# A change to a kernel

A Trainium2 kernel in raw Bass. Each change is traced through the code before it is run; then its result is given, and at the end why.

## The inputs

From the reference program:

~~~python
kernel_name = 'mk_perceiver_d2_seqx_r4_f1c90a'
~~~

The reference program's inputs, by name, type and shape:

~~~text
x: float32 [8, 64, 512]
ctx_1024: float32 [8, 1601, 256]
mask_BxS2_bf1: bool [8, 1601]
L0_xattn_Wq: float32 [512, 512]
L0_xattn_bq: float32 [512]
L0_xattn_Wk: float32 [256, 512]
L0_xattn_bk: float32 [512]
L0_xattn_Wv: float32 [256, 512]
L0_xattn_bv: float32 [512]
L0_xattn_Wkv_dca: float32 [256, 1024]
L0_xattn_bkv_dca: float32 [1024]
L0_xattn_qn_w: float32 [32]
L0_xattn_qn_b: float32 [32]
L0_xattn_kn_w: float32 [32]
L0_xattn_kn_b: float32 [32]
L0_xattn_kn_dca_w: float32 [32]
L0_xattn_kn_dca_b: float32 [32]
L0_xattn_Wo: float32 [512, 512]
L0_xattn_bo: float32 [512]
L0_attn_W_Q: float32 [16, 128, 512]
L0_attn_W_K: float32 [16, 128, 512]
L0_attn_W_V: float32 [16, 128, 512]
L0_attn_W_O: float32 [16, 512, 128]
L0_ffn_gate_w: float32 [8, 512]
L0_ffn_w_up: float32 [1408, 512]
L0_ffn_w_gate: float32 [1408, 512]
L0_ffn_w_down: float32 [512, 1408]
L0_ffn_up_A: float32 [8, 16, 512]
L0_ffn_up_B: float32 [8, 1408, 16]
L0_ffn_gate_A: float32 [8, 16, 512]
L0_ffn_gate_B: float32 [8, 1408, 16]
L0_ffn_down_A: float32 [8, 16, 1408]
L0_ffn_down_B: float32 [8, 512, 16]
L1_xattn_Wq: float32 [512, 2048]
L1_xattn_Wk: float32 [256, 1024]
L1_xattn_Wv: float32 [256, 1024]
L1_xattn_Wo: float32 [2048, 512]
L1_attn_w_qkv: float32 [2560, 512]
L1_attn_w_o: float32 [512, 2048]
L1_ffn_w_up: float32 [1024, 512]
L1_ffn_w_down: float32 [512, 1024]
~~~

## The kernel

This version passes the check below. Parts that the changes do not touch are left out, as marked.

~~~python
from contextlib import ExitStack
import numpy as np
import concourse.bass as bass
import concourse.mybir as mybir
F32 = mybir.dt.float32
F32R = mybir.dt.float32r
BF16 = mybir.dt.bfloat16
U8 = mybir.dt.uint8
U32 = mybir.dt.uint32
ALU = mybir.AluOpType
ACT = mybir.ActivationFunctionType
AX = mybir.AxisListType
P = 128
B, S, D = 8, 64, 512
T = B * S // P
DC = D // P
KEYS, DKV = 1601, 256
CC = DKV // P
BANK = 512
FULL = KEYS // P
# ... lines 21 to 32 left out
    def sb(self, name, shape, dt=F32):
        return self.stack.enter_context(self.nc.sbuf_tensor(f"{self.name}_{name}", shape, dt))
    def psum(self):
        return self.stack.enter_context(self.nc.psum_tensor(f"{self.name}_ps", [P, 8, BANK], F32))
    def sem(self, name):
        Stage.held.append(self.nc.alloc_semaphore(f"{self.name}_{name}"))
        return Stage.held[-1]
class Bank:
    def __init__(self, st, ps, index, uses):
        self.at, self.uses = ps[:, index, :], uses
        self.full, self.free = st.sem(f"full{index}"), st.sem(f"free{index}")
    def wait_free(self, pe, step, use):
        pe.wait_ge(self.free, self.uses * step + use + 1)
        return self.at
    def wait_full(self, eng, step, use):
        eng.wait_ge(self.full, self.uses * step + use + 1)
        return self.at
    def wait_copied(self, eng, step, use):
        eng.wait_ge(self.free, self.uses * step + use + 2)
class Schedule:
    def __init__(self, steps):
        self.steps, self.part, self.place, self.counts = steps, None, {}, {}
    def begin(self, part):
        self.part = part
    def add(self, name, bank):
        n = self.counts.setdefault((self.part, bank), 0)
        self.place[self.part, name] = (bank, n)
        self.counts[self.part, bank] = n + 1
    def find(self, part, step, name):
        bank, n = self.place[part, name]
        if part != "prologue":
            n = n + self.counts.get(("prologue", bank), 0) + self.counts.get(("body", bank), 0) * step
        return bank, n
def split(v, hi, lo, exact):
    return v.tensor_tensor(lo, exact, hi.bitcast(F32), ALU.subtract)
def matmul3(pe, out, lhs, rhs, start, stop, **kw):
    pe.matmul(out, lhs[0], rhs[0], start=start, stop=False, **kw)
    pe.matmul(out, lhs[0], rhs[1], start=False, stop=False, **kw)
    return pe.matmul(out, lhs[1], rhs[0], start=False, stop=stop, **kw)
class Link:
    def __init__(self, st, name):
        self.sem, self.n = st.sem(name), 0
# ... lines 75 to 79 left out
    def __init__(self, st, c, ps, banks=(0, 1), transposed=True):
        self.c, self.ps, self.banks, self.transposed = c, ps, banks, transposed
# ... lines 82 to 125 left out
        loaded = st.sem("loaded")
        with nc.Block() as block:
            @block.sync
            def _(sp):
                sp.dma_start(c.X[:, :, :], x.rearrange("b s d -> (b s) d").rearrange("(t p) d -> p t d", p=P)
                             ).then_inc(loaded, 16)
                sp.dma_start(c.ident[:, :], c.tables["identity"]).then_inc(loaded, 16)
                sp.wait_ge(loaded, 32)
            @block.vector
            def _(v):
                v.memset(c.minus_half[:, :], -0.5)
# ... lines 137 to 141 left out
            def _(sp):
                sp.dma_start(out.rearrange("b s d -> (b s) d").rearrange("(t p) d -> p t d", p=P), c.X[:, :, :]
                             ).then_inc(stored, 16)
                sp.wait_ge(stored, 16)
class SmallSoftmax:
    def __init__(self, st, scale, mask, groups=T, keys=P):
# ... lines 148 to 161 left out
    def vector_before_exp(self, v, bank, par, n, released=None):
        L = self.logits[par]
# ... lines 164 to 178 left out
    def vector_after_exp(self, v, par, n):
        R = self.probs[par]
# ... lines 181 to 197 left out
        ps = st.psum()
# ... lines 199 to 209 left out
        exact = st.sb("exact", [P, CC, 2, 2, 8 * HD0])
# ... lines 211 to 260 left out
                def load(sem, lst, dst, src):
                    sp.dma_start(dst, src).then_inc(sem, 16)
                    lst.append(1)
# ... lines 264 to 503 left out
        cols = lambda kt: slice(kt * P, kt * P + size(kt))
# ... lines 505 to 508 left out
        def window(text):
            return [(w[0], int(w[1:])) for w in text.split()]
# ... lines 511 to 538 left out
        sched = Schedule(B - 1)
        for part in ("prologue", "body", "last"):
# ... lines 541 to 556 left out
        full = [st.sem(f"full{i}") for i in range(8)]
        free = [st.sem(f"free{i}") for i in range(8)]
        v_free = st.sem("v_free")
        def wait_free(pe, part, b, name):
            bank, n = sched.find(part, b, name)
            pe.wait_ge(free[bank], n + 1)
            return ps[:, bank, :], full[bank]
        def wait_full(eng, part, b, name):
            bank, n = sched.find(part, b, name)
            eng.wait_ge(full[bank], n + 1)
            return ps[:, bank, :], free[bank]
        def wait_copied(eng, part, b, name):
            bank, n = sched.find(part, b, name)
            eng.wait_ge(free[bank], n + 2)
# ... lines 571 to 581 left out
        apart = st.sem("apart")
        def steps(eng, body):
            body("prologue", 0)
            with eng.Fori(0, B - 1) as b:
                body("body", b)
            body("last", B - 1)
# ... lines 588 to 590 left out
                def load(row):
                    sp.dma_start(y[:, 0:FULL, :], row[0:FULL * P].rearrange("(t p) n -> p t n", p=P)
                                 ).then_inc(y_loaded, 16)
                    sp.dma_start(y[0:TAIL0, FULL, :], row[FULL * P:MAIN0]).then_inc(y_loaded, 16)
# ... lines 595 to 821 left out
def x0_output(nc, c, d, outer, ps, ctxT):
    with Stage(nc, "x0c") as st:
        wo = st.sb("wo", [P, HG0, D])
        bo = st.sb("bo", [P, D])
        loaded, projected, biased = st.sem("loaded"), st.sem("projected"), st.sem("biased")
        with nc.Block() as block:
            @block.sync
            def _(sp):
                sp.dma_start(wo[:, :, :], d["L0_xattn_Wo"].rearrange("(g p) n -> p g n", p=P)).then_inc(loaded, 16)
                sp.dma_start(bo[:, :], d["L0_xattn_bo"].rearrange("(a n) -> a n", a=1).partition_broadcast(P)
                             ).then_inc(loaded, 16)
            @block.tensor
            def _(pe):
                pe.wait_ge(loaded, 32)
                for t in range(T):
                    for g in range(HG0):
                        mm = pe.matmul(ps[:, t, :], ctxT[:, g, t * P:(t + 1) * P], wo[:, g, :],
                                       start=(g == 0), stop=(g == HG0 - 1))
                    mm.then_inc(projected, 1)
# ... lines 841 to 849 left out
HA, HDA = 16, 128
def self_attention_0(nc, c, d):
    with Stage(nc, "a0") as st:
        ps = st.psum()
        wn = [[st.sb(f"wn{u}{k}", [P, D]) for k in range(3)] for u in range(2)]
        won = [st.sb(f"won{u}", [P, DC, P]) for u in range(2)]
        split_pair = lambda name, shape: [st.sb(f"{name}{i}", shape, F32R) for i in ("hi", "lo")]
        wT = [[split_pair(f"wT{u}{k}", [P, DC * P]) for k in range(2)] for u in range(2)]
        wvT = [st.sb(f"wvT{u}", [P, DC * P]) for u in range(2)]
        woT = [split_pair(f"woT{u}", [P, D]) for u in range(2)]
        xT = split_pair("xT", [P, DC, B * S])
        zT = [split_pair(f"zT{u}", [P, B * S]) for u in range(2)]
        zeros = st.sb("zeros", [P, P], F32R)
# ... lines 863 to 870 left out
        x_hi, x_done = st.sem("x_hi"), st.sem("x_done")
# ... lines 872 to 876 left out
        full = [st.sem(f"full{i}") for i in range(4)]
        free = [st.sem(f"free{i}") for i in range(4)]
        sources = (d["L0_attn_W_Q"], d["L0_attn_W_K"], d["L0_attn_W_V"])
        def window(h, text):
            return [(h + {"W": 1, "N": -1, "F": -1, "V": -1, "O": -2}.get(w[0], 0), w[0], int(w[1:] or 0))
                    for w in text.split()]
        FULL_WINDOW = "W0 P0 N W1 P1 O W2 P2 G F S V"
        STEPS = HA // 2 - 2
        def plan(part):
            if part == "prologue":
                return ([(0, "W", k) for k in range(3)] + window(0, "W0 P0 W1 P1 W2 P2 G S")
                        + window(1, "W0 P0 N W1 P1 W2 P2 G F S V"))
            if part == "body":
                return window(0, FULL_WINDOW) + window(1, FULL_WINDOW)
            return window(0, FULL_WINDOW) + window(1, "P0 N P1 O P2 G F S V") + window(2, "N O F V") + window(3, "O")
        sched = Schedule(STEPS)
        for part in ("prologue", "body", "last"):
            sched.begin(part)
            fill = 0
# ... lines 896 to 899 left out
        def wait_free(pe, part, i, name):
            bank, n = sched.find(part, i, name)
            pe.wait_ge(free[bank], n + 1)
            return ps[:, bank, :], full[bank]
        def wait_full(eng, part, i, name):
            bank, n = sched.find(part, i, name)
            eng.wait_ge(full[bank], n + 1)
            return ps[:, bank, :], free[bank]
        def wait_copied(eng, part, i, name):
            bank, n = sched.find(part, i, name)
            eng.wait_ge(free[bank], n + 2)
        def steps(eng, body):
            body("prologue", 0, 0)
            with eng.Fori(0, STEPS) as i:
                body("body", i, 2 * i + 2)
            body("last", STEPS, HA - 2)
        with nc.Block() as block:
            @block.sync
            def _(sp):
                def load_qkv(u, h):
                    for k, w in enumerate(sources):
                        sp.dma_start(wn[u][k][:, :], w[h].rearrange("a e d -> (a e) d")).then_inc(wn_loaded[u], 16)
# ... lines 922 to 936 left out
            def _(g):
                ln.gpsimd(g)
            @block.tensor
            def _(pe):
# ... lines 941 to 944 left out
                pe.wait_ge(x_done, T)
                pe.wait_ge(zeroed, 1)
                for t in range(T):
                    pe.matmul(ps[:, 4 + t, :], zeros[:, :], xT[0][:, 0, :], start=True, stop=False,
                              skip_group_check=True)
                def body(part, i, first):
                    for off, op, k in plan(part):
                        u, h = off % 2, first + off
                        nth = (i if part != "prologue" else -1) + (1 + off // 2)
                        if op in "WGPSFV":
                            out, done = wait_free(pe, part, i, (off, op, k))
                        if op == "W" and k == 0:
                            pe.wait_ge(wn_loaded[u], 48 * nth + 48)
                        if op == "G":
                            pe.wait_ge(won_loaded[u], 16 * nth + 16)
# ... lines 960 to 1008 left out
            def _(act):
                ln.scalar(act)
                for t in range(T):
                    act.wait_ge(ln.xT_done, t + 1)
                    act.activation(xT[0][:, :, t * P:(t + 1) * P], c.xT[:, :, t * P:(t + 1) * P], ACT.Copy
                                   ).then_inc(x_hi, 1)
                def body(part, i, first):
                    for off, op, k in plan(part):
# ... lines 1017 to 1025 left out
                        elif op == "W":
                            act.activation(wT[u][k][0][:, :], src, ACT.Copy).then_inc(wT_hi, 1)
# ... lines 1028 to 1041 left out
            def _(v):
                for sem in free:
                    v.sem_inc(sem, 1)
                v.memset(zeros[:, :].bitcast(F32), 0.0).then_inc(zeroed, 1)
                ln.vector(v)
                for t in range(T):
                    v.wait_ge(x_hi, t + 1)
                    rows = slice(t * P, (t + 1) * P)
                    split(v, xT[0][:, :, rows], xT[1][:, :, rows], c.xT[:, :, rows]).then_inc(x_done, 1)
                v.wait_ge(mask_loaded, 16)
                def body(part, i, first):
                    for off, op, k in plan(part):
                        u, h = off % 2, first + off
                        if op in "WGV":
# ... lines 1056 to 1064 left out
                            split(v, hi[:, :], lo[:, :], src).then_inc(done, 1)
# ... lines 1066 to 1076 left out
E, R, HF = 8, 16, 1408
HT = HF // P
ALPHA = 2.0
def expert_ffn(nc, c, d):
    with Stage(nc, "ff") as st:
        ps = st.psum()
        cb = [st.sb(f"cb{s}", [P, B * S]) for s in range(2)]
        mk = [st.sb(f"mk{s}", [P, B * S]) for s in range(2)]
        a0 = [st.sb(f"a0{k}", [P, B * S]) for k in range(2)]
        ad = [st.sb(f"ad{k}", [P, B * S]) for k in range(2)]
# ... lines 1087 to 1089 left out
def ffn_routing(nc, c, d, ps, cb, mk, a0, ad, bdT):
    with Stage(nc, "fr") as st:
# ... lines 1092 to 1107 left out
        loaded, loaded_b = st.sem("loaded"), st.sem("loaded_b")
# ... lines 1109 to 1116 left out
        with nc.Block() as block:
            @block.sync
            def _(sp):
                for dst, src in ((gw[:, :], d["L0_ffn_gate_w"]), (pick[:, :, :], c.tables["pick"]), (expert[:, :], c.tables["expert"]),
                                 (an[0][:, :], d["L0_ffn_up_A"].rearrange("e r d -> (e r) d")),
                                 (an[1][:, :], d["L0_ffn_gate_A"].rearrange("e r d -> (e r) d"))):
                    sp.dma_start(dst, src).then_inc(loaded, 16)
# ... lines 1124 to 1128 left out
            def _(g):
                ln.gpsimd(g)
            @block.tensor
            def _(pe):
                pe.wait_ge(loaded, 80)
                for j in range(DC):
                    mm = pe.transpose(ps[:, 2, j * E:(j + 1) * E], gw[:, j * P:(j + 1) * P], c.ident[0:E, 0:E])
                mm.then_inc(gw_flipped, 1)
                for k in range(2):
                    for j in range(DC):
                        mm = pe.transpose(ps[:, 3 + k, j * P:(j + 1) * P], an[k][:, j * P:(j + 1) * P], c.ident[:, :])
                    mm.then_inc(an_flipped, 1)
                pe.wait_ge(loaded_b, 64)
                for j in range(DC):
                    mm = pe.transpose(ps[:, 5, j * P:(j + 1) * P], bdn[:, j, :], c.ident[:, :])
# ... lines 1144 to 1147 left out
                for t in range(T):
                    for j in range(DC):
                        mm = pe.matmul(ps[:, 6, t * E:(t + 1) * E], c.xT[:, j, t * P:(t + 1) * P], gwT[:, j, :],
# ... lines 1151 to 1153 left out
                for k in range(2):
                    for j in range(DC):
                        mm = pe.matmul(ps[:, 3 + k, :], aT[k][:, j, :], c.xT[:, j, :], start=(j == 0), stop=(j == DC - 1))
                    mm.then_inc(a_ready, 1)
                pe.wait_ge(pairs_ready, 2)
                for k in range(2):
                    mm = pe.transpose(ps[0:8, 7, k * P:(k + 1) * P], pair[:, k, :, :].rearrange("p t s -> p (t s)"),
                                      c.ident[:, :])
# ... lines 1162 to 1173 left out
            def _(act):
                act.wait_ge(gw_flipped, 1)
                act.activation(gwT[:, :, :], ps[:, 2, 0:DC * E].rearrange("p (j e) -> p j e", j=DC), ACT.Copy
# ... lines 1177 to 1187 left out
            def _(v):
                ln.vector(v)
                v.wait_ge(logits_ready, 1)
                vec(v, v.tensor_copy(logits[:, :, :].rearrange("p t e -> p (t e)"), ps[:, 6, 0:T * E]))
                for t in range(T):
                    ins = v.max(top[:, t, :], logits[:, t, :])
                vec(v, ins)
                for t in range(T):
                    ins = v.max_index(where[:, t, :], top[:, t, :], logits[:, t, :])
                vec(v, ins)
# ... lines 1198 to 1200 left out
                v.tensor_copy(pairT[:, :, :].rearrange("p k n -> p (k n)"), ps[0:8, 7, 0:2 * P]).then_inc(gates_ready, 1)
                v.wait_ge(gates_ready, 1)
                gates = pairT[:, 0, :].rearrange("p (b s) -> p b s", s=S)
                vec(v, v.tensor_reduce(gmax[:, :], gates, AX.X, ALU.max))
                v.tensor_tensor(gates, gates, spread(gmax[:, :], S), ALU.subtract).then_inc(exp_in, 1)
                v.wait_ge(exp_out, 1)
                vec(v, v.tensor_reduce(gsum[:, :], gates, AX.X, ALU.add))
                vec(v, v.reciprocal(gsum[:, :], gsum[:, :]))
                v.tensor_tensor(gates, gates, spread(gsum[:, :], S), ALU.mult).then_inc(gates_ready, 1)
                v.wait_ge(loaded, 80)
                for s in range(2):
                    v.wait_ge(spread_ready, s + 1)
                    ins = v.tensor_scalar(mk[s][:, :], ps[:, (2, 5)[s], :], expert[:, :], ALPHA, ALU.is_equal, ALU.mult)
                vec(v, ins)
                v.wait_ge(a_ready, 2)
                for k in range(2):
                    v.tensor_tensor(a0[k][:, :], ps[:, 3 + k, :], mk[0][:, :], ALU.mult)
                    ins = v.tensor_tensor(a1[k][:, :], ps[:, 3 + k, :], mk[1][:, :], ALU.mult)
                vec(v, ins)
                for k in range(2):
                    v.tensor_tensor(ad[k][:, :], a1[k][:, :], a0[k][:, :], ALU.subtract)
                for s in range(2):
                    v.wait_ge(spread_ready, s + 3)
# ... lines 1224 to 1349 stand in the diff
                ins.then_inc(zeroed, 1)
                v.wait_ge(zeroed, 2)
                v.tensor_tensor(low[0][:, :], low[0][:, :], low[1][:, :], ALU.add).then_inc(low_done, 1)
                for t in range(T):
                    v.wait_ge(projected, t + 1)
                    v.tensor_tensor(c.X[:, t, :], c.X[:, t, :], ps[:, (2, 3, 6, 7)[t], :], ALU.add)
H1, HD1, KV1 = 16, 128, 8
PAIRS1 = H1 // 2
SCALE1 = HD1 ** -0.5
TAIL1 = KEYS - FULL * P
def cross_attention_1(nc, c, d):
    with Stage(nc, "x1") as st:
        ps = st.psum()
        qz = st.sb("qz", [P, H1, B * S])
        wkT = st.sb("wkT", [P, KV1, CC * P])
        y = st.sb("y", [P, KT, DKV])
        mask8 = st.sb("mask8", [P, KEYS], U8)
        y_loaded, mask_loaded = st.sem("y_loaded"), st.sem("mask_loaded")
        def load_context(sp, row):
            sp.dma_start(y[:, 0:FULL, :], row[0:FULL * P].rearrange("(t p) n -> p t n", p=P)).then_inc(y_loaded, 16)
            sp.dma_start(y[0:TAIL1, FULL, :], row[FULL * P:KEYS]).then_inc(y_loaded, 16)
        x1_queries(nc, c, d, ps, qz, wkT, mask8, load_context, mask_loaded)
        x1_attention(nc, c, d, ps, qz, wkT, y, mask8, load_context, y_loaded, mask_loaded)
        x1_output(nc, c, d, ps, qz)
def x1_queries(nc, c, d, ps, qz, wkT, mask8, load_context, mask_loaded):
    with Stage(nc, "x1a") as st:
# ... lines 1376 to 1379 left out
        flips = [Bank(st, ps, 2 + i, 0) for i in range(2)]
        q_banks = [Bank(st, ps, 4 + i, 0) for i in range(2)]
        with nc.Block() as block:
            @block.sync
            def _(sp):
                sp.dma_start(wk[:, :, :], d["L1_xattn_Wk"].rearrange("(c p) n -> p c n", p=P)).then_inc(wk_loaded, 16)
                for j in range(DC):
                    sp.dma_start(wq[:, j, :], d["L1_xattn_Wq"][j * P:(j + 1) * P, :]).then_inc(wq_loaded, 16)
                load_context(sp, d["ctx_1024"][0])
                sp.dma_start(mask8[:, :], d["mask_BxS2_bf1"][0:1, :].partition_broadcast(P)).then_inc(mask_loaded, 16)
            @block.gpsimd
            def _(g):
                ln.gpsimd(g)
            @block.tensor
            def _(pe):
                pe.wait_ge(wk_loaded, 16)
                for f in range(KV1 // 2):
                    out = flips[f % 2].wait_free(pe, 0, f // 2)
                    for m in range(2):
                        for k in range(CC):
                            mm = pe.transpose(out[:, (2 * m + k) * P:(2 * m + k + 1) * P],
                                              wk[:, k, (2 * f + m) * P:(2 * f + m + 1) * P], c.ident[:, :])
                    mm.then_inc(flips[f % 2].full, 1)
# ... lines 1403 to 1405 left out
                for h in range(H1):
                    out = q_banks[h % 2].wait_free(pe, 0, h // 2)
                    for j in range(DC):
                        mm = pe.matmul(out, wq[:, j, h * P:(h + 1) * P], c.xT[:, j, :],
                                       start=(j == 0), stop=(j == DC - 1))
                    mm.then_inc(q_banks[h % 2].full, 1)
            @block.scalar
            def _(act):
                for bank in (*flips, *q_banks):
                    act.sem_inc(bank.free, 1)
                for f in range(KV1 // 2):
                    src = flips[f % 2].wait_full(act, 0, f // 2)
                    act.activation(wkT[:, 2 * f:2 * f + 2, :].rearrange("p m n -> p (m n)"), src, ACT.Copy
                                   ).then_inc(flips[f % 2].free, 1)
                ln.scalar(act)
                for h in range(H1):
                    src = q_banks[h % 2].wait_full(act, 0, h // 2)
                    act.activation(qz[:, h, :], src, ACT.Copy).then_inc(q_banks[h % 2].free, 1)
            @block.vector
            def _(v):
                ln.vector(v)
def x1_attention(nc, c, d, ps, qz, wkT, y, mask8, load_context, y_loaded, mask_loaded):
    with Stage(nc, "x1b") as st:
# ... lines 1429 to 1432 left out
        rows_sb = [st.sb(f"rows{u}", [P, KEYS]) for u in range(4)]
# ... lines 1434 to 1439 left out
        py = st.sb("py", [P, CC, 2 * P])
# ... lines 1441 to 1444 left out
        cols = lambda kt: slice(kt * P, kt * P + size(kt))
        quads = [(0, 4), (4, 4), (8, 4), (FULL, 1)]
        pieces = [(k, 4 * j, 4) for k in range(CC) for j in range(3)] + [(None, FULL, 1)]
        def window(text):
            return [(w[0], tuple(int(x) for x in w[1:])) for w in text.split()]
# ... lines 1450 to 1468 left out
        def plan(part, b):
            if part == "prologue":
                return pieces_of(0, 0, FIRST)
            last = part == "last"
# ... lines 1473 to 1476 left out
        sched = Schedule(B - 1)
        for part in ("prologue", "body", "last"):
# ... lines 1479 to 1489 left out
        full = [st.sem(f"full{i}") for i in range(8)]
        free = [st.sem(f"free{i}") for i in range(8)]
        def wait_free(pe, part, b, name):
            bank, n = sched.find(part, b, name)
            pe.wait_ge(free[bank], n + 1)
            return ps[:, bank, :], full[bank]
        def wait_full(eng, part, b, name):
            bank, n = sched.find(part, b, name)
            eng.wait_ge(full[bank], n + 1)
            return ps[:, bank, :], free[bank]
        def wait_copied(eng, part, b, name):
            bank, n = sched.find(part, b, name)
            eng.wait_ge(free[bank], n + 2)
# ... lines 1503 to 1510 left out
        apart = st.sem("apart")
        NY, NQ = len(pieces), 4
        def y_piece(k):
            ch, t0, n = pieces[k]
# ... lines 1515 to 1524 left out
        def steps(eng, body):
            body("prologue", 0)
            with eng.Fori(0, B - 1) as b:
                body("body", b)
            body("last", B - 1)
        with nc.Block() as block:
            @block.sync
            def _(sp):
                sp.dma_start(wv, d["L1_xattn_Wv"].rearrange("(c p) n -> p c n", p=P)).then_inc(wv_loaded, 16)
                with sp.Fori(0, B - 1) as b:
                    sp.wait_ge(mask_done, b + 1)
                    sp.sem_inc(apart, 1)
# ... lines 1537 to 1540 left out
                    sp.sem_inc(apart, 1)
                    load_context(sp, d["ctx_1024"][bass.ds(b + 1, 1)].rearrange("a k n -> (a k) n"))
            @block.tensor
            def _(pe):
                pe.wait_ge(wv_loaded, 16)
                pe.wait_ge(padded, 2)
                def body(part, b):
                    for seq, g, op, k in plan(part, b):
                        if op == "Y":
                            ch, t0, n = pieces[k[0]]
# ... lines 1551 to 1553 left out
                            pe.sem_inc(apart, 1)
# ... lines 1555 to 1583 left out
                        if op == "F":
# ... lines 1585 to 1589 left out
                            pe.sem_inc(apart, 1)
# ... lines 1591 to 1594 left out
                        if op == "P":
                            ch, q = k
# ... lines 1597 to 1607 left out
                            if k == (CC - 1, 3):
                                mm.then_inc(full[7], 1)
# ... lines 1610 to 1620 left out
            def _(g_):
                def body(part, b):
                    for seq, g, op, k in plan(part, b):
                        if op == "V":
                            g_.wait_ge(yv_hi, 2 * seq + 2)
                            g_.sem_inc(apart, 1)
                            for exact, hi, lo in yv_parts:
                                split(g_, hi, lo, exact).then_inc(yv_done, 1)
                steps(g_, body)
            @block.vector
            def _(v):
# ... lines 1632 to 1635 left out
                def body(part, b):
                    for seq, g, op, k in plan(part, b):
                        if op == "M":
                            v.wait_ge(mask_loaded, 16 * seq + 16)
                            v.tensor_scalar(mask, mask8[:, :], 1.0, BIG, ALU.subtract, ALU.mult).then_inc(mask_done, 1)
                        if op in "YQ":
# ... lines 1642 to 1645 left out
                            else:
                                hi, lo = q_piece(k[0])
                            v.wait_ge(y_hi, y_count(part, seq, op, k))
                            split(v, hi, lo, src).then_inc(done, 1)
                            v.sem_inc(apart, 1)
                            wait_copied(v, part, b, (op, None, k))
                            v.sem_inc(yT_done, 1)
                        if op == "S":
# ... lines 1654 to 1657 left out
                            if g == 0 and k == (0, 0):
                                v.sem_inc(apart, 1)
# ... lines 1660 to 1685 left out
                        if op == "F":
# ... lines 1687 to 1691 left out
                            hi, lo = (a[0:m, t0:t0 + n, u * P:(u + 1) * P] for a in pT)
# ... lines 1693 to 1695 left out
            def _(act):
                def body(part, b):
                    for seq, g, op, k in plan(part, b):
                        if op in "YQ":
# ... lines 1700 to 1703 left out
                            else:
                                hi, _lo = q_piece(k[0])
# ... lines 1706 to 1735 left out
def x1_output(nc, c, d, ps, zT):
    with Stage(nc, "x1c") as st:
        wo = st.sb("wo", [P, H1, D])
        loaded, projected = [st.sem(f"loaded{i}") for i in range(4)], st.sem("projected")
        with nc.Block() as block:
            @block.sync
            def _(sp):
                for h in range(0, H1, 4):
                    sp.dma_start(wo[:, h:h + 4, :], d["L1_xattn_Wo"][h * P:(h + 4) * P, :].rearrange("(h p) n -> p h n", p=P)
                                 ).then_inc(loaded[h // 4], 16)
# ... lines 1746 to 1756 left out
            def _(v):
                for t in range(T):
                    v.wait_ge(projected, t + 1)
                    v.tensor_tensor(c.X[:, t, :], c.X[:, t, :], ps[:, t, :], ALU.add)
HR, KVR, HDR = 32, 4, 64
PAIRSR = HR // KVR // 2
def self_attention_1(nc, c, d):
    with Stage(nc, "a1") as st:
        ps = st.psum()
        split_pair = lambda name, shape: [st.sb(f"{name}{i}", shape, F32R) for i in ("hi", "lo")]
        wn = [st.sb(f"wn{u}", [P, D]) for u in range(2)]
        won = [st.sb(f"won{u}", [P, DC, P]) for u in range(2)]
        wkvn = [st.sb(f"wkvn{k}", [HDR, D]) for k in range(2)]
        wT = [split_pair(f"wT{u}", [P, DC * P]) for u in range(2)]
# ... lines 1771 to 1773 left out
        xT = split_pair("xT", [P, DC, B * S])
        zT = [split_pair(f"zT{u}", [P, B * S]) for u in range(2)]
        zeros = st.sb("zeros", [P, P], F32R)
# ... lines 1777 to 1791 left out
        x_hi, x_done = st.sem("x_hi"), st.sem("x_done")
# ... lines 1793 to 1800 left out
        apart = st.sem("apart")
        projected = st.sem("projected")
        full = [st.sem(f"full{i}") for i in range(4)]
        free = [st.sem(f"free{i}") for i in range(4)]
        def window(off, text):
            return [(off + {"W": 1, "A": 1, "N": -1, "F": -1, "V": -1, "O": -2}.get(w[0], 0), w[0], int(w[1:] or 0))
                    for w in text.split()]
# ... lines 1808 to 1811 left out
        STEPS = KVR - 1
# ... lines 1813 to 1822 left out
        sched = Schedule(STEPS)
        for part in ("prologue", "body", "last"):
# ... lines 1825 to 1830 left out
        def wait_free(pe, part, i, name):
            bank, n = sched.find(part, i, name)
            pe.wait_ge(free[bank], n + 1)
            return ps[:, bank, :], full[bank]
        def wait_full(eng, part, i, name):
            bank, n = sched.find(part, i, name)
            eng.wait_ge(full[bank], n + 1)
            return ps[:, bank, :], free[bank]
        def wait_copied(eng, part, i, name):
            bank, n = sched.find(part, i, name)
            eng.wait_ge(free[bank], n + 2)
# ... lines 1842 to 1845 left out
        def steps(eng, body):
            body("prologue", 0, -2)
            with eng.Fori(0, STEPS) as i:
                body("body", i, PAIRSR * i + 2)
            body("last", STEPS, PAIRS - 2)
# ... lines 1851 to 1863 left out
                def reload(u, m):
                    sp.wait_ge(wT_done, m - 1)
                    sp.sem_inc(apart, 1)
                    load_query(u, m)
                    sp.wait_ge(wo_done, m - 1)
                    sp.sem_inc(apart, 1)
                    load_out(u, m)
# ... lines 1871 to 2093 left out
HI = 1024
# ... lines 2095 to 2097 left out
def ternary_ffn(nc, c, d):
    with Stage(nc, "tf") as st:
        ps = st.psum()
        wn = [st.sb(f"wn{k}", [P, 4096]) for k in range(2)]
        low = st.sb("low", [P, 4096], BF16)
        wq = [st.sb(f"wq{k}", [P, 4096], BF16) for k in range(2)]
        wT = [st.sb("wupT", [P, 4, HI], BF16), st.sb("wdownT", [P, 8, D], BF16)]
# ... lines 2105 to 2117 left out
        loaded, tables = [st.sem(f"loaded{k}") for k in range(2)], st.sem("tables")
# ... lines 2119 to 2127 left out
        W, Y = ps[:, 2:4, :], ps[:, 6:8, :]
# ... lines 2129 to 2131 left out
            def _(sp):
                sp.dma_start(hada[:, :], c.tables["hadamard"]).then_inc(tables, 16)
                sp.dma_start(wn[0][:, :].rearrange("p (t n) -> p t n", n=D), d["L1_ffn_w_up"].rearrange("(t p) n -> p t n", p=P)
                             ).then_inc(loaded[0], 16)
                sp.dma_start(wn[1][:, :].rearrange("p (t n) -> p t n", n=HI), d["L1_ffn_w_down"].rearrange("(t p) n -> p t n", p=P)
                             ).then_inc(loaded[1], 16)
            @block.gpsimd
            def _(g):
                ln.gpsimd(g)
# ... lines 2141 to 2316 left out
        first = m % HDR < HDR // 2
# ... lines 2318 to 2325 left out
        self.xn = sb("xn", [P, T, D])
        self.xT = sb("xT", [P, DC, B * S])
        self.ident = sb("ident", [P, P])
# ... lines 2329 to 2360 left out
~~~

## The check

Each version is built for the chip and then run in the instruction-level simulator with its race detector on. The run must end, and the outputs must be finite and agree with the reference within bounds. A version can fail by a data race, a semaphore race, a deadlock, NaN or inf, wrong values, a read of memory that it has not written, or a refusal by the build. The simulator fills memory that was never written with NaN and refuses most reads of bytes that still belong to an earlier tile.

## Change 1, to the kernel above

~~~diff
--- before.py
+++ after.py
@@ -1224,126 +1224,240 @@
                     v.tensor_copy(cb[s][:, :], ps[:, s, :])
 def ffn_hidden(nc, c, d, ps, cb, mk, a0, ad, bdT):
     with Stage(nc, "fh") as st:
-        wn = [st.sb(f"wn{k}", [P, D]) for k in range(2)]
-        bn = [st.sb(f"bn{k}", [P, P]) for k in range(2)]
-        wdn = st.sb("wdn", [P, DC, P])
-        adn = st.sb("adn", [P, P])
-        wT = [st.sb(f"wT{k}", [P, DC, P]) for k in range(2)]
-        bT = [st.sb(f"bT{k}", [P, P]) for k in range(2)]
-        adT = st.sb("adT", [P, P])
-        wdT = st.sb("wdT", [P, HT, D])
-        silu = [st.sb(f"silu{s}", [P, B * S]) for s in range(2)]
-        prod = [st.sb(f"prod{s}", [P, B * S]) for s in range(2)]
-        ch = [st.sb(f"ch{s}", [P, B * S]) for s in range(2)]
-        mixed = st.sb("mixed", [P, HT, B * S])
+        split_pair = lambda name, shape: [st.sb(f"{name}{i}", shape, F32R) for i in ("hi", "lo")]
+        wn = [[st.sb(f"wn{u}{k}", [P, D]) for k in range(2)] for u in range(2)]
+        bn = [[st.sb(f"bn{u}{k}", [P, P]) for k in range(2)] for u in range(2)]
+        adn = [st.sb(f"adn{u}", [P, P]) for u in range(2)]
+        wdn = [st.sb(f"wdn{u}", [P, DC, P]) for u in range(2)]
+        wT = [[split_pair(f"wT{u}{k}", [P, D]) for k in range(2)] for u in range(2)]
+        bT = [split_pair(f"bT{u}", [P, 2 * P]) for u in range(2)]
+        adT = [st.sb(f"adT{u}", [P, P]) for u in range(2)]
+        wdT = split_pair("wdT", [P, HT, D])
+        xT = split_pair("xT", [P, DC, B * S])
+        low_in = [[split_pair(f"in{s}{k}", [P, B * S]) for k in range(2)] for s in range(2)]
+        silu, prod = [c.xn[:, s, :] for s in range(2)], [c.xn[:, 2 + s, :] for s in range(2)]
+        ch = [[c.xT[:, 2 * u + s, :] for s in range(2)] for u in range(2)]
+        both = [st.sb(f"both{u}", [P, B * S]) for u in range(2)]
+        mixed = split_pair("mixed", [P, HT, B * S])
         low = [st.sb(f"low{s}", [P, B * S]) for s in range(2)]
-        flips = [Bank(st, ps, i, 2) for i in range(2)]
-        loaded = st.sem("loaded")
+        zeros = st.sb("zeros", [P, P])
+        loaded = [st.sem(f"loaded{u}") for u in range(2)]
+        loaded_d = [st.sem(f"loaded_d{u}") for u in range(2)]
+        x_hi, x_done = st.sem("x_hi"), st.sem("x_done")
+        w_hi, w_done = st.sem("w_hi"), st.sem("w_done")
+        wd_hi, wd_done = st.sem("wd_hi"), st.sem("wd_done")
         u_ready, g_ready = st.sem("u_ready"), st.sem("g_ready")
         silu_done, prod_done = st.sem("silu_done"), st.sem("prod_done")
-        ch_done, mixed_done = st.sem("ch_done"), st.sem("mixed_done")
+        ch_done, both_done, mixed_hi, mixed_done = st.sem("ch_done"), st.sem("both_done"), st.sem("mixed_hi"), st.sem("mixed_done")
         low_ready = st.sem("low_ready")
         low_done = st.sem("low_done")
         projected = st.sem("projected")
-        zeros = st.sb("zeros", [P, B * S])
         zeroed = st.sem("zeroed")
+        apart = st.sem("apart")
+        FLIP_BANKS = (0, 1, 6, 7)
+        full = {b: st.sem(f"full{b}") for b in FLIP_BANKS}
+        free = {b: st.sem(f"free{b}") for b in FLIP_BANKS}
         U, G, LOW = ps[:, 2, :], ps[:, 3, :], (ps[:, 4, :], ps[:, 5, :])
+        def window(off, text):
+            return [(off + {"W": 1, "w": 1, "L": 1, "l": 1, "A": -1}.get(w[0], 0), w[0], int(w[1:] or 0))
+                    for w in text.split()]
+        TILE = "U0 G0 W0 W1 U1 G1 w0 w1 A0 A1 L l D d"
+        STEPS = (HT - 3) // 2
+        assert HT == 2 * STEPS + 3
+        def plan(part):
+            if part == "prologue":
+                return window(0, "W0 w0 W1 w1 L l") + window(1, "U0 G0 W0 W1 U1 G1 w0 w1 L l D d")
+            if part == "body":
+                return window(0, TILE) + window(1, TILE)
+            return window(0, TILE) + window(1, "U0 G0 U1 G1 D d A0 A1") + window(2, "A0 A1")
+        sched = Schedule(STEPS)
+        for part in ("prologue", "body", "last"):
+            sched.begin(part)
+            fill = 0
+            for off, op, k in plan(part):
+                if op in "WLD":
+                    sched.add((off, op, k), FLIP_BANKS[fill % 4])
+                    fill += 1
+        def wait_free(pe, part, i, name):
+            bank, n = sched.find(part, i, name)
+            pe.wait_ge(free[bank], n + 1)
+            return ps[:, bank, :], full[bank]
+        def wait_full(eng, part, i, name):
+            bank, n = sched.find(part, i, name)
+            eng.wait_ge(full[bank], n + 1)
+            return ps[:, bank, :], free[bank]
+        def wait_copied(eng, part, i, name):
+            bank, n = sched.find(part, i, name)
+            eng.wait_ge(free[bank], n + 2)
+        def steps(eng, body):
+            body("prologue", 0, -1)
+            with eng.Fori(0, STEPS) as i:
+                body("body", i, 2 * i + 1)
+            body("last", STEPS, HT - 2)
+        def nth_of_parity(part, i, off):
+            return (i if part != "prologue" else -1) + (off + 1) // 2
         with nc.Block() as block:
             @block.sync
             def _(sp):
-                with sp.Fori(0, HT) as i:
-                    flips[0].wait_free(sp, i, 0)
-                    flips[1].wait_free(sp, i, 0)
-                    rows = bass.ds(i * P, P)
+                def load(u, m):
+                    rows = bass.ds(m * P, P)
                     for k, w in enumerate((d["L0_ffn_w_up"], d["L0_ffn_w_gate"])):
-                        sp.dma_start(wn[k][:, :], w[rows, :]).then_inc(loaded, 16)
-                    sp.dma_start(wdn[:, :, :], d["L0_ffn_w_down"][:, rows].rearrange("(t p) h -> p t h", p=P)).then_inc(loaded, 16)
-                    sp.dma_start(adn[:, :], d["L0_ffn_down_A"][:, :, rows].rearrange("e r h -> (e r) h")).then_inc(loaded, 16)
+                        sp.dma_start(wn[u][k][:, :], w[rows, :]).then_inc(loaded[u], 16)
+                    sp.dma_start(adn[u][:, :], d["L0_ffn_down_A"][:, :, rows].rearrange("e r h -> (e r) h")).then_inc(loaded[u], 16)
                     for k, w in enumerate((d["L0_ffn_up_B"], d["L0_ffn_gate_B"])):
-                        sp.dma_start(bn[k][:, :].rearrange("p (e r) -> p e r", e=E),
-                                     w[:, rows, :].rearrange("e p r -> p e r")).then_inc(loaded, 16)
+                        sp.dma_start(bn[u][k][:, :].rearrange("p (e r) -> p e r", e=E),
+                                     w[:, rows, :].rearrange("e p r -> p e r")).then_inc(loaded[u], 16)
+                def load_down(u, m):
+                    sp.dma_start(wdn[u][:, :, :], d["L0_ffn_w_down"][:, bass.ds(m * P, P)].rearrange("(t p) h -> p t h", p=P)
+                                 ).then_inc(loaded_d[u], 16)
+                def reload(u, m):
+                    sp.wait_ge(w_done, 3 * m - 3)
+                    sp.sem_inc(apart, 1)
+                    load(u, m)
+                    sp.wait_ge(wd_done, m - 1)
+                    sp.sem_inc(apart, 1)
+                    load_down(u, m)
+                for u in range(2):
+                    load(u, u)
+                    load_down(u, u)
+                with sp.Fori(0, STEPS) as i:
+                    for u in range(2):
+                        reload(u, 2 * i + (u + 2))
+                reload(0, HT - 1)
             @block.tensor
             def _(pe):
                 pe.wait_ge(zeroed, 1)
                 for s in range(2):
-                    pe.matmul(LOW[s], zeros[:, 0:P], zeros[:, :], start=True, stop=True)
-                with pe.Fori(0, HT) as i:
-                    pe.wait_ge(loaded, 96 * i + 96)
-                    for f in range(4):
-                        out = flips[f % 2].wait_free(pe, i, f // 2)
-                        if f < 2:
-                            srcs = [wn[f][:, j * P:(j + 1) * P] for j in range(DC)]
-                        elif f == 2:
-                            srcs = [bn[0][:, :], bn[1][:, :], adn[:, :]]
-                        else:
-                            srcs = [wdn[:, j, :] for j in range(DC)]
-                        for j, src in enumerate(srcs):
-                            mm = pe.transpose(out[:, j * P:(j + 1) * P], src, c.ident[:, :])
-                        mm.then_inc(flips[f % 2].full, 1)
-                    for k, (bank, ready) in enumerate(((U, u_ready), (G, g_ready))):
-                        flips[k].wait_copied(pe, i, 0)
-                        pe.wait_ge(silu_done if k == 0 else prod_done, 2 * i + 2)
-                        for j in range(DC):
-                            pe.matmul(bank, wT[k][:, j, :], c.xT[:, j, :], start=(j == 0), stop=False,
-                                      skip_group_check=True)
-                        if k == 0:
-                            flips[0].wait_copied(pe, i, 1)
-                        pe.matmul(bank, bT[k][:, :], a0[k][:, :], start=False, stop=True, skip_group_check=True
-                                  ).then_inc(ready, 1)
-                    for k, (bank, ready, read) in enumerate(((U, u_ready, silu_done), (G, g_ready, prod_done))):
-                        pe.wait_ge(read, 2 * i + 3)
-                        pe.matmul(bank, bT[k][:, :], ad[k][:, :], start=False, stop=True, skip_group_check=True
-                                  ).then_inc(ready, 1)
-                    for s in range(2):
-                        pe.wait_ge(ch_done, 2 * i + s + 1)
-                        pe.matmul(LOW[s], adT[:, :], ch[s][:, :], start=False, stop=True, skip_group_check=True
-                                  ).then_inc(low_ready, 1)
+                    pe.matmul(LOW[s], zeros[:, :], a0[0][:, :], start=True, stop=True)
+                pe.wait_ge(x_done, DC + 4)
+                def body(part, i, first):
+                    for off, op, k in plan(part):
+                        u, h = (off + 1) % 2, first + off
+                        nth = nth_of_parity(part, i, off)
+                        if op in "WLD":
+                            out, done = wait_free(pe, part, i, (off, op, k))
+                            if op == "W" and k == 0:
+                                pe.wait_ge(loaded[u], 80 * nth + 80)
+                            if op == "D":
+                                pe.wait_ge(loaded_d[u], 16 * nth + 16)
+                            pe.sem_inc(apart, 1)
+                            srcs = {"W": [wn[u][k][:, j * P:(j + 1) * P] for j in range(DC)],
+                                    "L": [bn[u][0][:, :], bn[u][1][:, :], adn[u][:, :]],
+                                    "D": [wdn[u][:, j, :] for j in range(DC)]}[op]
+                            for j, src in enumerate(srcs):
+                                mm = pe.transpose(out[:, j * P:(j + 1) * P], src, c.ident[:, :])
+                            mm.then_inc(done, 1)
+                        if op in "UG":
+                            m = "UG".index(op)
+                            bank, ready, read = ((U, u_ready, silu_done), (G, g_ready, prod_done))[m]
+                            pe.wait_ge(read, 2 * h + k + 2)
+                            if k == 0:
+                                pe.wait_ge(w_done, 3 * h + 3)
+                                for j in range(DC):
+                                    matmul3(pe, bank, [a[:, j * P:(j + 1) * P] for a in wT[u][m]],
+                                            [a[:, j, :] for a in xT], start=(j == 0), stop=False, skip_group_check=True)
+                            matmul3(pe, bank, [a[:, m * P:(m + 1) * P] for a in bT[u]], [a[:, :] for a in low_in[k][m]],
+                                    start=False, stop=True, skip_group_check=True).then_inc(ready, 1)
+                        if op == "A":
+                            pe.wait_ge(ch_done, 2 * h + k + 1)
+                            pe.matmul(LOW[k], adT[u][:, :], ch[u][k], start=False, stop=True, skip_group_check=True
+                                      ).then_inc(low_ready, 1)
+                steps(pe, body)
                 pe.wait_ge(mixed_done, HT)
-                flips[1].wait_copied(pe, HT - 1, 1)
-                pe.wait_ge(low_done, 1)
+                pe.wait_ge(wd_done, HT)
+                pe.wait_ge(prod_done, 2 * HT + 2)
                 for t in range(T):
-                    if t == 2:
-                        pe.wait_ge(low_done, 1)
                     bank = ps[:, (2, 3, 6, 7)[t], :]
                     cols = slice(t * P, (t + 1) * P)
                     for k in range(HT):
-                        pe.matmul(bank, mixed[:, k, cols], wdT[:, k, :], start=(k == 0), stop=False)
+                        matmul3(pe, bank, [a[:, k, cols] for a in mixed], [a[:, k, :] for a in wdT],
+                                start=(k == 0), stop=False)
+                    if t == 0:
+                        pe.wait_ge(low_done, 1)
                     pe.matmul(bank, low[0][:, cols], bdT[:, :], start=False, stop=True).then_inc(projected, 1)
             @block.scalar
             def _(act):
-                for bank in flips:
-                    act.sem_inc(bank.free, 1)
-                act.sem_inc(silu_done, 2)
-                with act.Fori(0, HT) as i:
-                    for f in range(4):
-                        src = flips[f % 2].wait_full(act, i, f // 2)
-                        if f < 2:
-                            ins = act.activation(wT[f][:, :, :].rearrange("p j e -> p (j e)"), src, ACT.Copy)
-                        elif f == 2:
-                            act.activation(bT[0][:, :], src[:, 0:P], ACT.Copy)
-                            act.activation(bT[1][:, :], src[:, P:2 * P], ACT.Copy)
-                            ins = act.activation(adT[:, :], src[:, 2 * P:3 * P], ACT.Copy)
-                        else:
-                            ins = act.activation(wdT[:, bass.ds(i, 1), :].rearrange("p a n -> p (a n)"), src, ACT.Copy)
-                        ins.then_inc(flips[f % 2].free, 1)
-                    for s in range(2):
-                        act.wait_ge(u_ready, 2 * i + s + 1)
-                        act.wait_ge(prod_done, 2 * i + s + 1)
-                        act.activation(silu[s][:, :], U, ACT.Silu).then_inc(silu_done, 1)
+                for sem in (silu_done, silu_done):
+                    act.sem_inc(sem, 1)
+                for j in range(DC):
+                    act.activation(xT[0][:, j, :], c.xT[:, j, :], ACT.Copy).then_inc(x_hi, 1)
+                for s, ins in enumerate((a0, ad)):
+                    for k in range(2):
+                        act.activation(low_in[s][k][0][:, :], ins[k][:, :], ACT.Copy).then_inc(x_hi, 1)
+                def body(part, i, first):
+                    for off, op, k in plan(part):
+                        u, h = (off + 1) % 2, first + off
+                        if op in "wld":
+                            src, done = wait_full(act, part, i, (off, op.upper(), k))
+                        if op == "w":
+                            act.activation(wT[u][k][0][:, :], src, ACT.Copy).then_inc(w_hi, 1)
+                        if op == "l":
+                            act.activation(adT[u][:, :], src[:, 2 * P:3 * P], ACT.Copy).then_inc(w_hi, 1)
+                            act.activation(bT[u][0][:, :], src[:, 0:2 * P], ACT.Copy).then_inc(w_hi, 1)
+                        if op == "d":
+                            act.activation(wdT[0][:, bass.ds(h, 1), :].rearrange("p a n -> p (a n)"), src, ACT.Copy
+                                           ).then_inc(wd_hi, 1)
+                        if op == "U":
+                            act.wait_ge(u_ready, 2 * h + k + 1)
+                            act.wait_ge(prod_done, 2 * h + k + 1)
+                            act.activation(silu[k], U, ACT.Silu).then_inc(silu_done, 1)
+                steps(act, body)
+            @block.gpsimd
+            def _(g_):
+                def body(part, i, first):
+                    for off, op, k in plan(part):
+                        u, h = (off + 1) % 2, first + off
+                        if op == "G" and k == 1:
+                            hi, lo = (a[:, bass.ds(h, 1), :].rearrange("p a n -> p (a n)") for a in mixed)
+                            g_.wait_ge(both_done, h + 1)
+                            g_.sem_inc(apart, 1)
+                            g_.tensor_copy(hi, both[u][:, :]).then_inc(mixed_hi, 1)
+                            g_.wait_ge(mixed_hi, h + 1)
+                            g_.sem_inc(apart, 1)
+                            split(g_, hi, lo, both[u][:, :]).then_inc(mixed_done, 1)
+                steps(g_, body)
             @block.vector
             def _(v):
+                for sem in (*free.values(), prod_done, prod_done):
+                    v.sem_inc(sem, 1)
                 v.memset(zeros[:, :], 0.0).then_inc(zeroed, 1)
-                v.sem_inc(prod_done, 2)
-                with v.Fori(0, HT) as i:
-                    for s in range(2):
-                        v.wait_ge(silu_done, 2 * i + s + 3)
-                        v.wait_ge(g_ready, 2 * i + s + 1)
-                        v.tensor_tensor(prod[s][:, :], silu[s][:, :], G, ALU.mult).then_inc(prod_done, 1)
-                        v.wait_ge(prod_done, 2 * i + s + 3)
-                        v.tensor_tensor(ch[s][:, :], prod[s][:, :], cb[s][:, :], ALU.mult).then_inc(ch_done, 1)
-                    v.wait_ge(ch_done, 2 * i + 2)
-                    v.tensor_tensor(mixed[:, bass.ds(i, 1), :].rearrange("p a n -> p (a n)"), ch[0][:, :], ch[1][:, :],
-                                    ALU.add).then_inc(mixed_done, 1)
+                parts = [(c.xT[:, j, :], [a[:, j, :] for a in xT]) for j in range(DC)] + [
+                    (ins[k][:, :], [a[:, :] for a in low_in[s][k]]) for s, ins in enumerate((a0, ad)) for k in range(2)]
+                for n, (exact, (hi, lo)) in enumerate(parts):
+                    v.wait_ge(x_hi, n + 1)
+                    split(v, hi, lo, exact).then_inc(x_done, 1)
+                v.wait_ge(x_done, DC + 4)
+                def body(part, i, first):
+                    for off, op, k in plan(part):
+                        u, h = (off + 1) % 2, first + off
+                        if op in "wld":
+                            src, done = wait_full(v, part, i, (off, op.upper(), k))
+                            if op == "d":
+                                v.wait_ge(wd_hi, h + 1)
+                                hi, lo = (a[:, bass.ds(h, 1), :].rearrange("p a n -> p (a n)") for a in wdT)
+                            elif op == "w":
+                                v.wait_ge(w_hi, 4 * h + (k + 1))
+                                hi, lo = (a[:, :] for a in wT[u][k])
+                            else:
+                                v.wait_ge(w_hi, 4 * h + 4)
+                                hi, lo = (a[:, :] for a in bT[u])
+                            split(v, hi, lo, src[:, 0:2 * P] if op == "l" else src).then_inc(done, 1)
+                            wait_copied(v, part, i, (off, op.upper(), k))
+                            v.sem_inc(wd_done if op == "d" else w_done, 1)
+                        if op == "G":
+                            v.wait_ge(silu_done, 2 * h + k + 3)
+                            v.wait_ge(g_ready, 2 * h + k + 1)
+                            v.tensor_tensor(prod[k], silu[k], G, ALU.mult).then_inc(prod_done, 1)
+                            v.wait_ge(prod_done, 2 * h + k + 3)
+                            v.tensor_tensor(ch[u][k], prod[k], cb[k][:, :], ALU.mult).then_inc(ch_done, 1)
+                            if k == 1:
+                                v.wait_ge(ch_done, 2 * h + 2)
+                                if part != "prologue":
+                                    v.wait_ge(mixed_done, h)
+                                    v.sem_inc(apart, 1)
+                                v.tensor_tensor(both[u][:, :], ch[u][0], ch[u][1], ALU.add
+                                                ).then_inc(both_done, 1)
+                steps(v, body)
                 v.wait_ge(low_ready, 2 * HT)
                 for s in range(2):
                     ins = v.tensor_tensor(low[s][:, :], LOW[s], mk[s][:, :], ALU.mult)
~~~

### Trace

1. The hunk rewrites `ffn_hidden` only.
- Buffers: weight tiles doubled by parity `u`. `wT`, `bT`, `wdT`, `xT`, `low_in`, `mixed` become F32R hi/lo pairs. `silu`/`prod` lie in `c.xn`, `ch` in `c.xT`, and `both` is new.
- Banks: flips move to 0, 1, 6, 7. U stays in 2, G in 3, LOW in 4 and 5.
- SP: `load`, `load_down`, `reload`. PE: planned W/L/D transposes, U/G `matmul3`, lagging A. ACT: hi copies and Silu. GpSimd: the `mixed` split. DVE: lo parts, products, `both`.
- Tail: waits on `mixed_done`, `wd_done`, `prod_done`, then `matmul3`.

2. Plan offsets. HT=11, so STEPS=4 and the assert gives 11=8+3. The prologue has `first`=-1: W/L at off 1 is h=0, then U/G/D at off 1 is h=0 and W/L at off 2 is h=1. Body i=0 has U,G,D for h=1, W,L for h=2, A for h=0; then U,G,D 2, W,L 3, A 1. Body i=3 ends with U 8, W 9, A 7. Last has `first`=9: U 9, W 10, A 8, D 9; U 10, D 10, A 9; A 10. Each tile gets every operation once. `u=(off+1)%2` is 1 at off 0 (odd h) and 0 at off 1, so it equals h mod 2.

3. Schedule. Prologue fills are W0 W1 L W0 W1 L D on banks 0,1,6,0,1,6,7 (counts 2,2,2,1). A body trip is 8 fills, two per bank. Last is 0,1,6,7,0. `find` adds the prologue count plus 2 per step, and last passes i=4. Lower-case names w, l, d receive the same offset as W, L, D, so `op.upper()` finds the entry. No name repeats inside a part.

4. Loads. Five DMAs of 16 make 80. `nth` for W off 1 in body i is i+1 for h=2i+2; off 2 also gives i+1 for h=2i+3. Prologue gives 0 and 0. Last gives 5 for h=10, and D at off 0 gives 4 for h=9. `reload(u, m)` overwrites tile m-2: `w_done` is 3(m-1) when that tile is copied, exactly `3 * m - 3`; `wd_done, m - 1` likewise. All 80 of a load were awaited by PE before the next load on that semaphore, so increments do not mix.

5. Flip copies. ACT raises `w_hi` four times per tile: w0, w1, adT, bT. DVE waits 4h+k+1 or 4h+4. Do ACT and DVE read one bank together? For `l`, DVE waits for the final ACT copy; for `w` and `d`, for its hi. Only DVE's split raises `free`, after ACT has finished, so one release per fill suffices, matching n+1 and n+2 with the initial 1.

6. Rewriting wT. ACT writes `wT[u]` for h+1 after the fill of W(h+1). PE issues that after U0,G0 of h, hence after U,G of h-1, the last readers. The Trainium skill's TensorE page has MATMULs start and complete in program order, so `full` covers them. `bT` for h+1 follows L(h+1), after G1(h-1). `adT` for h+1 follows L too, and A0 A1 of h-1 come before L in TILE.

7. U and G. `silu_done` starts at 2, by two increments over the repeated name. U0 of h waits 2h+2, U1 waits 2h+3, so ACT has read the previous value. `prod_done` also starts at 2 and guards G alike. Silu waits `prod_done` 2h+k+1, meaning the product of h-1 with that k has read `silu[k]`. DVE waits 2h+k+3 for silu and then for its product. Is k=1 added correctly? U0 begins with start=True and nothing else touches banks 2 and 3, so the has_written bits stay set and `low_in[1]` (ad) is accumulated. The index `low_in[k][m]` agrees with `low_in[s][k]` from (a0, ad).

8. Overlays. `ch` lies over `c.xT`. ACT reads `c.xT` up to `x_hi`=4 and DVE until `x_done`; DVE waits `DC + 4`=8 before the body, and PE now reads only the copy. `ch[u][k]` at h replaces that of h-2: A(h-2) precedes G0(h) on PE and DVE waits `g_ready` 2h+k+1. The `both` add of h-2 is finished because h-1 waited `mixed_done` h-1. `c.xn` is read by nothing printed here; earlier use lies in a separate block.

9. `both` and `mixed`. GpSimd waits `both_done` h+1, copies hi, waits `mixed_hi` h+1, then splits. DVE waits `mixed_done` h before writing `both[u]`, stricter than the h-1 needed. The prologue skips it only for h=0. Both GpSimd instructions use SBUF only.

10. Could the queues lock? In window h, PE does U0, G0, W0, W1 (banks freed in window h-1), U1, G1, A, L, D. ACT does both Silus, then w0, w1, l, d. DVE does G0, G1, then w0, w1, l, d. U1 needs silu k=0, which needs U0; G1 needs product 0, which needs G0; A needs `ch` of h-1. U0(h+1) needs `w_done` 3h+6, raised by l in window h, whose L is already issued. At body h=2, bank 0 was freed in h=1. `reload` m=2 needs only `w_done` 3 and `wd_done` 1. No cycle.

11. LOW is opened by zeros times `a0[0]`: `zeros` is memset before `zeroed`, and `a0` came from routing, finite. 22 A matmuls meet `low_ready` 2*HT. Tail: `wd_done` 11 is DVE's last copy, so banks 6 and 7 are drained; `prod_done` 24 frees 2 and 3, both engines' reads included; `mixed_done` 11 covers lo. `low_done` precedes the read of `low[0]`.

12. SBUF bytes per partition in `fh`: wn 8192, bn 2048, adn 1024, wdn 4096, wT 16384, bT 4096, adT 1024, wdT 45056, xT 16384, in 16384, both 4096, mixed 45056, low 4096, zeros 512: 168448. Context X, xn, xT, ident: 25088. Outer cb, mk, a0, ad: 16384, plus `bdT`, 512 columns wide as a matmul operand, 2048. Total 211968 against about 212,800. That leaves about 800 bytes for unprinted context constants such as `minus_half`. Lines 2329 on are left out, so the total cannot be closed; the printed part fits.

13. Operands: DVE splits take one PSUM input each; F32R pairs feed both sides of `matmul3`; dynamic slices touch the free dimension. The GpSimd hi copy is a cast to F32R, and its split subtracts the hi actually stored, so the residual is consistent.

14. Forecast: counts, offsets and reuse all close. The riskiest new access is `ch` over `c.xT`, closed by `v.wait_ge(x_done, DC + 4)`. The open risk is a refusal for space, with about 800 bytes left on the printed sum. A pass is the likelier result.

Verdict before the run: it passes the check (chance of passing: 77 in 100).

### Result

The version passed the check.

## Why change 1 passed

A near version failed with a data race:

~~~text
RaceCondition: Single-core race (core 0)
WRITE(fh_adT0) without proper synchronization with prior op READ(fh_adT0) which is PE instruction #4989, but this WRITE is only synchronized with PE instructions through #4983.
Prior Instruction I-7047 :  PE Matmult wait:S[fh_ch_done]>=R[PE_tmp_7044] out=[dt.float32@ff_ps_set+2560:[[4096, 128], [1, 512]]] in=[dt.float32@xT_set+512:[[2048, 128], [1, 512]], dt.float32@fh_adT0_set:[[128, 128], [1, 128]]] start_tensor_calc=False stop_tensor_calc=True tile_size=(128, 128) tile_position=(0, 0)  update:S[fh_low_ready]++1
[cut]
~~~

From that version to this one:

~~~diff
--- before.py
+++ after.py
@@ -1262,5 +1262,5 @@
             return [(off + {"W": 1, "w": 1, "L": 1, "l": 1, "A": -1}.get(w[0], 0), w[0], int(w[1:] or 0))
                     for w in text.split()]
-        TILE = "U0 G0 W0 W1 U1 G1 w0 w1 L l D d A0 A1"
+        TILE = "U0 G0 W0 W1 U1 G1 w0 w1 A0 A1 L l D d"
         STEPS = (HT - 3) // 2
         assert HT == 2 * STEPS + 3
~~~

The tightest reuse is `adT[u]`. In TILE, "A" has offset -1 and "L"/"l" offset +1, so within one window A reads tile h-1 while `l` rewrites tile h+1, in the same parity buffer. The latest PE work that ACT has waited for before `act.activation(adT[u][:, :], ...)` is L's transposes, through their full count. That count covers a PE instruction only if it was issued before L. `TILE = "U0 G0 W0 W1 U1 G1 w0 w1 A0 A1 L l D d"` puts both A matmuls before L, and the Trainium skill's TensorE page says matmuls complete in program order.

The near version had `L l D d A0 A1`. Its message names a write of `fh_adT0` against PE #4989, which waits on `fh_ch_done`, reads `fh_adT0_set` and writes `ff_ps_set+2560`. Since 2560 = 5 × 512, that is bank 5, LOW[1], so the reader is A1. The write is synchronized only through #4983. If ids count the matmuls alone, D's four transposes, A0 and A1 are exactly the six that follow, so #4983 is likely L's last transpose. The part of the message shown does not name the writer, but the only line that writes `adT` is ACT's copy.

The rule comes from the message and the code: a wait covers only PE work up to the instruction that raised it.

On a chip. No chip run of this version is shown, and a pass in the simulator leaves that open.

The trace in hindsight. The forecast was right. Step 6 decided it: "A0 A1 of h-1 come before L in TILE", with PE program order making `full` cover the last reader. The near run confirms that this order is what matters.

Step 3 is false in "on banks 0,1,6,0,1,6,7". With `FLIP_BANKS[fill % 4]`, the seven prologue fills take 0,1,6,7,0,1,6. Its counts 2,2,2,1 are right, so nothing after it changes. Step 13's "DVE splits take one PSUM input each" holds only for the flip copies: the eight splits of `c.xT`, `a0` and `ad` before the body read SBUF alone, which breaks no rule on PSUM inputs.

Step 12 recounts correctly: 168448 + 25088 + 16384 + 2048 = 211968, leaving about 800 bytes. It rested on left-out context lines and on an inferred `bdT` width; the pass settles that the space sufficed. Step 8's claim on `c.xn` rested on printed lines only, and the pass reports no conflict there in the simulator.

To carry over. When a double-buffered tile has a lagging reader on one engine and a leading rewriter released by that engine's semaphore, check that the lagging read is issued before the instruction raising that semaphore. Check it in the plan string, with each operation's offset applied.
